# A change to a kernel

A Trainium2 kernel in Tile for eight cores. Each change is traced through the code before it is run; then its result is given, and at the end why.

## The inputs

From the reference program:

~~~python
kernel_name = 'mk_hybrid_d1_jaxref_r8_991441'
~~~

The reference program's inputs, by name, type and shape, before any split over the cores:

~~~text
L0_attn_a_x: bfloat16 [8, 512, 128]
L0_attn_a_Wq: bfloat16 [128, 128]
L0_attn_a_bq: bfloat16 [128]
L0_attn_a_Wk: bfloat16 [128, 128]
L0_attn_a_bk: bfloat16 [128]
L0_attn_a_Wv: bfloat16 [128, 128]
L0_attn_a_bv: bfloat16 [128]
L0_attn_a_Wo: bfloat16 [128, 128]
L0_attn_a_bo: bfloat16 [128]
L0_attn_b_head_mask: bfloat16 [16]
L0_attn_b_qkv_w: bfloat16 [384, 128]
L0_attn_b_qkv_b: bfloat16 [384]
L0_attn_b_fc_w: bfloat16 [128, 128]
L0_attn_b_fc_b: bfloat16 [128]
L0_ffn_router_scale: bfloat16 [128]
L0_ffn_router_w: bfloat16 [128, 8]
L0_ffn_gating_w: bfloat16 [8, 2, 256, 128]
L0_ffn_linear_w: bfloat16 [8, 256, 128]
L0_ffn_per_expert_scale: bfloat16 [8]
~~~

## The kernel

This version passes the check below. Lines that stand in the diff are not repeated here, as marked.

~~~python
import numpy as np
import ml_dtypes
from concourse import mybir
import concourse.bass as bass
BF = mybir.dt.bfloat16
F32 = mybir.dt.float32
FR = mybir.dt.float32r
H = mybir.dt.float16
I32 = mybir.dt.int32
U32 = mybir.dt.uint32
A = mybir.AluOpType
AF = mybir.ActivationFunctionType
AX = mybir.AxisListType
PSUM = bass.MemoryType.PSUM
ACT = mybir.EngineType.Activation
def input_shard_spec():
    return {"L0_attn_a_x": (("core_a", "core_b", "hbm"), None, None)}
def _bf(a):
    return np.ascontiguousarray(a.astype(ml_dtypes.bfloat16))
def _tables():
    p = np.arange(128)
    ident = np.eye(128)
    stk = (p[:, None] % 32 == p[None, :] % 32) * 1.0
    bmask = (p[:, None] // 32 == p[None, :] // 32) * 1.0
    gsel = np.zeros((128, 4, 16))
    for kt in range(4):
        gsel[p, kt, 4 * kt + p // 32] = 1.0
    rowm = (p[:, None] % 32 // 8 == np.arange(4)[None, :]) * 1.0
    iota = np.tile(np.arange(8.0), (128, 1))
    main = np.concatenate([ident, stk, bmask, gsel.reshape(128, 64), rowm, iota], axis=1)
    gselT = gsel.transpose(2, 1, 0).reshape(16, 512)
    sel8 = np.zeros((16, 8, 128))
    for e in range(8):
        sel8[e, e, :] = 1.0
    small = np.concatenate([gselT, sel8.reshape(16, 1024)], axis=1)
    return _bf(main), _bf(small)
def kernel(tc, ins, outs):
    nc = tc.nc
    out = outs[0]
    x = ins["L0_attn_a_x"]
    t_main, t_small = _tables()
    d_main = nc.inline_tensor(t_main, name="tab_main")
    d_small = nc.inline_tensor(t_small, name="tab_small")
    V, S_, PE, G = nc.vector, nc.scalar, nc.tensor, nc.gpsimd
    with nc.allow_low_precision("bf16 operands"), tc.tile_pool(name="cs", bufs=1) as cs, tc.tile_pool(
        name="sb", bufs=2
# ... lines 47 to 53 stand in the diff
        def misc(shape, dt, name):
            return pm.tile(shape, dt, name=name, tag="misc")
        cache = {}
        def T(name, shape, dt):
            if name not in cache:
                cache[name] = cs.tile(shape, dt, name=name)
            return cache[name]
        def bcast(ap, n):
# ... lines 62 to 67 stand in the diff
        nc.scalar.dma_start_transpose(out=wT[:, 0, :], in_=ins["L0_attn_a_Wq"][:, :])
        nc.scalar.dma_start_transpose(out=wT[:, 1, :], in_=ins["L0_attn_a_Wk"][:, :])
        tabm = cs.tile([128, t_main.shape[1]], BF, name="tabm")
        nc.gpsimd.dma_start(out=tabm[:], in_=d_main[:])
        bqc = cs.tile([128, 1], BF, name="bqc")
        nc.sync.dma_start(out=bqc[:], in_=ins["L0_attn_a_bq"].rearrange("(p o) -> p o", o=1))
        wo = cs.tile([128, 128], BF, name="wo")
        nc.sync.dma_start(out=wo[:], in_=ins["L0_attn_a_Wo"][:, :])
        S_.preload_act_table_set("natural_log_exp_and_others")
        nc.scalar.dma_start_transpose(out=wT[:, 2, :], in_=ins["L0_attn_a_Wv"][:, :])
        tabs = cs.tile([16, t_small.shape[1]], BF, name="tabs")
        nc.gpsimd.dma_start(out=tabs[:], in_=d_small[:])
        bvc = cs.tile([128, 1], BF, name="bvc")
        nc.sync.dma_start(out=bvc[:], in_=ins["L0_attn_a_bv"].rearrange("(p o) -> p o", o=1))
        rows = cs.tile([1, 1024], BF, name="rows")
        o_bo, o_qb, o_fb, o_hm, o_pe = 256, 384, 768, 896, 912
        def row_load(off, n):
# ... lines 85 to 101 stand in the diff
        row_load(o_fb, "attn_b_fc_b")
        row_load(o_hm, "attn_b_head_mask")
        qkvT = cs.tile([128, 384], BF, name="qkvT")
        nc.sync.dma_start_transpose(out=qkvT[:], in_=ins["L0_attn_b_qkv_w"][:, :])
        fcT = cs.tile([128, 128], BF, name="fcT")
        nc.sync.dma_start_transpose(out=fcT[:], in_=ins["L0_attn_b_fc_w"][:, :])
        ident = tabm[:, 0:128]
        stk = tabm[:, 128:256]
        bmask = tabm[:, 256:384]
        ones = cs.tile([1, 128], BF, name="ones")
        V.memset(ones[:], 1.0)
        mhalf = cs.tile([128, 4], F32, name="mhalf")
        V.memset(mhalf[:], -0.5)
        econst = cs.tile([128, 4], F32, name="econst")
        V.memset(econst[:], 2.718281828459045)
        id32 = cs.tile([128, 128], F32, name="id32")
        G.tensor_copy(out=id32[:], in_=ident)
        gself = cs.tile([128, 64], FR, name="gself")
        G.tensor_copy(out=gself[:], in_=tabm[:, 384:448])
        gsel = lambda kt: gself[:, 16 * kt : 16 * kt + 16]
        gselT = cs.tile([16, 512], FR, name="gselT")
        G.tensor_copy(out=gselT[:], in_=tabs[:, 0:512])
        idh = cs.tile([128, 128], H, name="idh")
        G.tensor_copy(out=idh[:], in_=ident)
        rowm = cs.tile([128, 4], F32, name="rowm")
        iota = cs.tile([128, 8], F32, name="iota")
        def ln_norm(xs, n, tag, want_rms=False, act=False):
            st = sb.tile([128, n, 6], F32, name="st", tag="st" + tag)
            mv = sb.tile([128, n, 2], F32, name="mv", tag="mv" + tag)
            ve = sb.tile([128, n], F32, name="ve", tag="ve" + tag)
            rs = sb.tile([128, n], F32, name="rs", tag="rs" + tag)
            xn = sb.tile([128, n, 128], F32, name="xn", tag="xn" + tag)
            for t in range(n):
                V.bn_stats(st[:, t, :], xs[:, t, :])
            for t in range(n):
                V.bn_aggr(mv[:, t, :], st[:, t, :])
            V.tensor_scalar(ve[:], mv[:, :, 1], 1e-5, None, A.add)
            if act:
                lv = sb.tile([128, n], F32, name="lv", tag="lv" + tag)
                S_.activation(lv[:], ve[:], AF.Ln)
                S_.activation(rs[:], lv[:], AF.Exp, scale=-0.5)
            else:
                G.tensor_tensor(rs[:], ve[:], mhalf[:, 0:n], A.pow)
            for t in range(n):
                V.tensor_scalar(xn[:, t, :], xs[:, t, :], mv[:, t, 0:1], rs[:, t : t + 1], A.subtract, A.mult)
            rms = None
            if want_rms:
                r2 = sb.tile([128, n], F32, name="r2", tag="r2" + tag)
                rms = sb.tile([128, n], F32, name="rms", tag="rms" + tag)
                V.tensor_tensor(r2[:], rs[:], rs[:], A.mult)
                V.tensor_tensor(r2[:], r2[:], mv[:, :, 1], A.mult)
                V.tensor_scalar(r2[:], r2[:], 1e-6, None, A.add)
                G.tensor_tensor(rms[:], r2[:], mhalf[:, 0:n], A.pow)
            return xn, rms
        def transposed(xn, n, ps):
# ... lines 157 to 169 stand in the diff
                PE.transpose(pt[:, 512 * h + 128 * t : 512 * h + 128 * t + 128], xn[:, 2 * h + t, :], id32[:])
        xTr = [cs.tile([128, 256], FR, name="xTr%d" % h) for h in range(2)]
# ... lines 172 to 177 stand in the diff
            PE.matmul(pg[:, 512 * h : 512 * h + 256], lhsT=AW[:], rhs=xTr[h][:], start=True, stop=True)
# ... lines 179 to 185 stand in the diff
                PE.matmul(ps[:, 256 * kt : 256 * kt + 256], lhsT=xTr[kt // 2][:, 128 * (kt % 2) : 128 * (kt % 2) + 128], rhs=gT[h][:], start=True, stop=True)
# ... lines 187 to 198 stand in the diff
            lnD = cs.tile([16, 256], F32, name="lnD%d" % h)
# ... lines 200 to 224 stand in the diff
        G.tensor_scalar(pes[:], bb[:, 128:136], 1.0 / 64.0, None, A.mult)
        rwf = cs.tile([128, 8], F32, name="rwf")
        rscf = cs.tile([128, 1], F32, name="rscf")
        G.tensor_copy(out=rscf[:], in_=rsc[:])
# ... lines 229 to 235 stand in the diff
            for kt in range(4):
                PE.matmul(ppf, lhsT=stk, rhs=W[:, kt, :], start=(kt == 0), stop=False)
            for i in range(2):
# ... lines 239 to 244 stand in the diff
                    PE.matmul(py[64 * i : 64 * i + 64, t, :], lhsT=PTm[:, i, t:128:2], rhs=vA[:, 2 * h + i, :], start=True, stop=True)
# ... lines 246 to 251 stand in the diff
            V.tensor_copy(out=xT[:], in_=pt[:])
            x32 = T("x32" + tag, [128, 256], F32)
            if x32_act is None:
                V.tensor_copy(out=x32[:], in_=pt[:])
            else:
                x32_act.append(lambda: S_.copy(x32[:], pt[:]))
            return xT, x32, rms
        def router(x32, rms, tag, late=False):
            pl = misc([128, 2, 8], F32, "pl")
            for t in range(2):
                PE.matmul(pl[:, t, :], lhsT=x32[:, 128 * t : 128 * t + 128], rhs=rwf[:], start=True, stop=True)
            l = pl
            m8 = sb.tile([128, 2, 8], F32, name="m8", tag="m8")
            i8 = sb.tile([128, 2, 8], U32, name="i8", tag="i8")
            for t in range(2):
                V.max(m8[:, t, :], l[:, t, :])
            d = sb.tile([128, 2], F32, name="d", tag="d")
            V.tensor_tensor(d[:], m8[:, :, 1], m8[:, :, 0], A.subtract)
            V.tensor_tensor(d[:], d[:], rms[:], A.mult)
            e2 = sb.tile([128, 2], F32, name="e2", tag="e2")
            G.tensor_tensor(e2[:], econst[:, 0:2], d[:], A.pow)
            for t in range(2):
                V.max_index(i8[:, t, :], m8[:, t, :], l[:, t, :])
            i8f = sb.tile([128, 2, 2], F32, name="i8f", tag="i8f")
            V.tensor_copy(out=i8f[:], in_=i8[:, :, 0:2])
            mk = sb.tile([128, 2, 2, 8], F32, name="mk", tag="mk")
            for k in range(2):
                V.tensor_tensor(mk[:, k], bcast(iota[:], 2), bcast_in(i8f[:, :, k], 8), A.is_equal)
                V.tensor_tensor(mk[:, k], mk[:, k], bcast(pes[:], 2), A.mult)
            r12 = sb.tile([128, 2, 2], F32, name="r12", tag="r12")
            V.tensor_scalar(r12[:, 1], e2[:], 1.0, None, A.add)
            V.reciprocal(r12[:, 0], r12[:, 1])
            V.tensor_tensor(r12[:, 1], r12[:, 0], e2[:], A.mult)
            for k in range(2):
                V.tensor_tensor(mk[:, k], mk[:, k], bcast_in(r12[:, k], 8), A.mult)
            cb = sb.tile([128, 2, 8], H, name="cb", tag="cb")
            V.tensor_tensor(cb[:], mk[:, 0], mk[:, 1], A.add)
            cl = sb.tile([128, 2, 4], F32, name="cl", tag="cl")
# ... lines 290 to 301 stand in the diff
                self.gs, self.xs, self.ps = {}, {}, {}
                self.n = 0
                self.stop = 31
            def gate0(self, pr):
                p0 = big("p0")
                for ee in range(2):
                    for hh in range(2):
                        PE.matmul(p0[:, 512 * ee + 256 * hh : 512 * ee + 256 * hh + 256], lhsT=gwT[:, 2 * pr + ee, 0, 128 * hh : 128 * hh + 128], rhs=self.xT[:], start=True, stop=True)
                g = ep.tile([128, 1024], H, name="g", tag="g", bufs=8)
                S_.activation(g[:], p0[:], AF.Gelu_apprx_tanh)
                self.gs[pr] = g
            def scale(self, q, cT, act):
                pcb = big("pcb")
                for ee in range(4):
                    e = 4 * q + ee
                    PE.matmul(pcb[:, 256 * ee : 256 * ee + 256], lhsT=tabs[0:8, 512 + 128 * e : 640 + 128 * e], rhs=cT[:], start=True, stop=True)
                x_ = ep.tile([128, 4, 256], H, name="xs", tag="xs", bufs=4)
                if act:
                    cs_ = ep.tile([128, 4, 256], H, name="cbs", tag="cbs", bufs=2)
                    S_.copy(cs_[:].rearrange("p a b -> p (a b)"), pcb[:])
                    V.tensor_tensor(x_[:], bcast(self.xT[:], 4), cs_[:], A.mult)
# ... lines 323 to 328 stand in the diff
                    e = 2 * pr + ee
                    rhs = self.xT[:] if late else self.xs[e // 4][:, e % 4, :]
                    for hh in range(2):
                        PE.matmul(p1[:, 512 * ee + 256 * hh : 512 * ee + 256 * hh + 256], lhsT=gwT[:, e, 1, 128 * hh : 128 * hh + 128], rhs=rhs, start=True, stop=True)
                if hold:
                    s = ep.tile([128, 1024], H, name="p1s", tag="p1s", bufs=4)
                    V.tensor_copy(out=s[:], in_=p1[:])
                    self.ps[pr] = s
                else:
                    self.ps[pr] = p1
            def late(self, pr):
                if pr == 0:
                    self.py = big("py")
                    self.stop = 15
                h = ep.tile([128, 1024], H, name="h", tag="h", bufs=4)
                V.scalar_tensor_tensor(h[:], self.ps[pr][:], 1.0 / 64.0, self.gs[pr][:], A.mult, A.mult)
                for ee in range(2):
                    for t in range(2):
                        o = 512 * t + 128 * (2 * pr + ee)
                        for hh in range(2):
                            PE.matmul(
                                self.py[:, o : o + 128],
                                lhsT=h[:, 512 * ee + 256 * hh + 128 * t : 512 * ee + 256 * hh + 128 * t + 128],
                                rhs=lw[:, 2 * pr + ee, hh, :],
                                start=(hh == 0),
                                stop=(hh == 1),
                            )
            def combine(self, xin, cl):
                r = sb.tile([128, 2, 128], F32, name="lc", tag="lc")
                for e in range(4):
                    for t in range(2):
                        o = 512 * t + 128 * e
                        V.scalar_tensor_tensor(r[:, t, :], self.py[:, o : o + 128], cl[:, t, e : e + 1], xin[:, t, :] if e == 0 else r[:, t, :], A.mult, A.add)
                return r
            def down(self, pr):
                if self.n == 0:
                    self.acc = pa.tile([128, 2, 128], F32, name="acc", tag="acc")
                h = ep.tile([128, 1024], H, name="h", tag="h", bufs=4)
                V.tensor_tensor(h[:], self.gs[pr][:], self.ps[pr][:], A.mult)
                for ee in range(2):
                    for hh in range(2):
                        for t in range(2):
                            PE.matmul(
                                self.acc[:, t, :],
                                lhsT=h[:, 512 * ee + 256 * hh + 128 * t : 512 * ee + 256 * hh + 128 * t + 128],
                                rhs=lw[:, 2 * pr + ee, hh, :],
                                start=(self.n == 0),
                                stop=(self.n == self.stop),
                                skip_group_check=True,
                            )
                            self.n += 1
            def finish(self, xin, xout):
                V.scalar_tensor_tensor(xout[:], self.acc[:], 64.0, xin[:], A.mult, A.add)
        x3 = [cs.tile([128, 2, 128], F32, name="x3_%d" % h) for h in range(2)]
        x3b = [cs.tile([128, 2, 128], F32, name="x3b_%d" % h) for h in range(2)]
        qT = [cs.tile([128, 256], H, name="qT%d" % h) for h in range(2)]
        km = [cs.tile([128, 4, 256], H, name="km%d" % h) for h in range(2)]
        vB = [cs.tile([128, 2, 16, 9], H, name="vB%d" % h) for h in range(2)]
        cols = cs.tile([128, 8], F32, name="cols")
        fcb = cs.tile([128, 128], F32, name="fcb")
        qkvv = cs.tile([128, 3, 128], BF, name="qkvv")
        def b_consts():
            for h in range(2):
                G.memset(vB[h][:], 1.0)
            G.tensor_copy(out=rowm[:], in_=tabm[:, 448:452])
            for c in range(3):
                G.tensor_copy(out=qkvv[:, c].rearrange("d (h r) -> d h r", r=8), in_=qkvT[:].rearrange("d (h c r) -> d c h r", c=3, r=8)[:, c])
            qbv = rows[:, o_qb : o_qb + 384].rearrange("o (h c r) -> o c h r", c=3, r=8)
            qbr = cs.tile([1, 4, 128], BF, name="qbr")
            for c in range(3):
                G.tensor_copy(out=qbr[:, c].rearrange("o (h r) -> o h r", r=8), in_=qbv[:, c])
            G.tensor_copy(out=qbr[:, 3].rearrange("o (h r) -> o h r", r=8), in_=bcast_in(rows[:, o_hm : o_hm + 16], 8))
            pc = misc([128, 512], F32, "pc")
            for c in range(4):
                PE.matmul(pc[:, 2 + c : 3 + c], lhsT=qbr[:, c, :], rhs=ones[:, 0:1], start=True, stop=True)
            PE.matmul(pc[:, 128:256], lhsT=ones[:], rhs=rows[:, o_fb : o_fb + 128], start=True, stop=True)
# ... lines 405 to 417 stand in the diff
            for t in range(2):
                PE.matmul(pq[:, 512 + 128 * t : 640 + 128 * t], lhsT=xT[:, 128 * t : 128 * t + 128], rhs=qkvv[:, 2], start=True, stop=True)
            V.tensor_scalar(qT[h][:], pq[:, 0:256], cols[:, 2:3], cols[:, 6:7], A.add, A.mult)
            kT = sb.tile([128, 256], H, name="kT", tag="kT")
            V.tensor_scalar(kT[:], pq[:, 256:512], cols[:, 3:4], cols[:, 5:6], A.add, A.mult)
            for i in range(4):
# ... lines 424 to 477 stand in the diff
            V.tensor_tensor(x4[hq][:], x3b[hq][:], pf[:], A.add)
        z = [cs.tile([128, 2, 128], BF, name="z%d" % h) for h in range(2)]
        every = [cs.tile([128, 8, 256], BF, name="every%d" % h) for h in range(2)]
        def gather(h):
            with tc.collective(replica_groups=[list(range(8))], shared_outs=[every[h][:]], sems=1) as cc:
                (recv,) = cc.sems
                cc.remote_dma_broadcast_einops(every[h][:], z[h][:].rearrange("p a b -> p (a b)"), remote_sem=recv, repeat="R p f -> S p R f")
                cc.wait_inc(recv, 16, acquire=[every[h][:]])
            for r in range(0, 8, 4):
# ... lines 487 to 576 stand in the diff
        gather(0)
        m1.gate0(1)
        m1.gate1(1, late=True)
        m1.late(0)
# ... lines 581 to 586 stand in the diff
            m1.gate1(pr)
            m1.down(pr)
        m1.finish(lc, z[1])
        gather(1)
~~~

## The check

Each version is built for the chip and then run in the instruction-level simulator with its race detector on. The run must end, and the outputs must be finite and agree with the reference within bounds. A version can fail by a data race, a semaphore race, a deadlock, NaN or inf, wrong values, a read of memory that it has not written, or a refusal by the build. The simulator fills memory that was never written with NaN and refuses most reads of bytes that still belong to an earlier tile. Tile gives a tile its slot at its first write; tiles of one tag take their slots in the order in which the code first writes them, while other ready work may be reordered; a deadlock over slots is found when the kernel is built.

## Change 1, to the kernel above

~~~diff
--- before.py
+++ after.py
@@ -47,7 +47,7 @@
     ) as sb, tc.tile_pool(name="ep", bufs=6) as ep, tc.tile_pool(name="pb", bufs=3, space=PSUM) as pb, tc.tile_pool(
         name="pa", bufs=1, space=PSUM
     ) as pa, tc.tile_pool(name="pm", bufs=1, space=PSUM) as pm, tc.manual_schedule(
-        engines={ACT, mybir.EngineType.SP}
+        engines={ACT, mybir.EngineType.SP, mybir.EngineType.PE}
     ):
         def big(name):
             return pb.tile([128, 1024], F32, name=name, tag="big")
@@ -62,6 +62,12 @@
             return ap.unsqueeze(1).to_broadcast([ap.shape[0], n, ap.shape[1]])
         def bcast_in(ap, n):
             return ap.unsqueeze(len(ap.shape)).to_broadcast(list(ap.shape) + [n])
+        zer = cs.tile([128, 512], BF, name="zer")
+        V.memset(zer[:], 0.0)
+        def warm(n, w=512):
+            p = big("wm")
+            for _ in range(n):
+                PE.matmul(p[:, 0:w], lhsT=zer[:, 0:128], rhs=zer[:, 0:w], start=True, stop=True)
         xa = cs.tile([128, 4, 128], BF, name="xa")
         nc.sync.dma_start(out=xa[:], in_=x[0].rearrange("(t p) d -> p t d", p=128))
         wT = cs.tile([128, 3, 128], BF, name="wT")
@@ -85,17 +91,17 @@
             src = ins["L0_" + n][:]
             nc.sync.dma_start(out=rows[:, off : off + src.shape[0]], in_=src.rearrange("(o n) -> o n", o=1))
         row_load(o_bo, "attn_a_bo")
+        row_load(o_pe, "ffn_per_expert_scale")
         xr = cs.tile([128, 2, 2, 128], BF, name="xr")
         nc.sync.dma_start(out=xr[:], in_=x[0].rearrange("(h p t) d -> p h t d", h=2, t=2))
+        rw0 = cs.tile([128, 8], BF, name="rw0")
+        nc.sync.dma_start(out=rw0[:], in_=ins["L0_ffn_router_w"][:, :])
+        rsc = cs.tile([128, 1], BF, name="rsc")
+        nc.sync.dma_start(out=rsc[:], in_=ins["L0_ffn_router_scale"].rearrange("(p o) -> p o", o=1))
         gwT = cs.tile([128, 8, 2, 256], BF, name="gwT")
         nc.sync.dma_start_transpose(
             out=gwT[:].rearrange("p e g h -> p (e g h)"), in_=ins["L0_ffn_gating_w"].rearrange("e g h d -> (e g h) d")
         )
-        row_load(o_pe, "ffn_per_expert_scale")
-        rw0 = cs.tile([128, 8], BF, name="rw0")
-        nc.sync.dma_start(out=rw0[:], in_=ins["L0_ffn_router_w"][:, :])
-        rsc = cs.tile([128, 1], BF, name="rsc")
-        nc.sync.dma_start(out=rsc[:], in_=ins["L0_ffn_router_scale"].rearrange("(p o) -> p o", o=1))
         lw = cs.tile([128, 8, 2, 128], BF, name="lw")
         nc.sync.dma_start(out=lw[:], in_=ins["L0_ffn_linear_w"].rearrange("e (k p) d -> p e k d", p=128))
         row_load(o_qb, "attn_b_qkv_b")
@@ -157,13 +163,15 @@
             for t in range(n):
                 PE.transpose(ps[:, 128 * t : 128 * t + 128], xn[:, t, :], id32[:])
         xn, _ = ln_norm(xa, 4, "a", act=True)
+        warm(14)
         pw = misc([128, 512], F32, "pw")
         PE.matmul(pw[:, 0:128], lhsT=wT[:, 0, :], rhs=wT[:, 1, :], start=True, stop=True)
         PE.matmul(pw[:, 256:257], lhsT=wT[:, 1, :], rhs=bqc[:], start=True, stop=True)
         AW = cs.tile([128, 128], FR, name="AW")
-        V.tensor_copy(out=AW[:], in_=pw[:, 0:128])
+        S_.copy(AW[:], pw[:, 0:128])
         u = cs.tile([128, 1], F32, name="u")
-        V.tensor_copy(out=u[:], in_=pw[:, 256:257])
+        S_.copy(u[:], pw[:, 256:257])
+        warm(4)
         pt = big("ptA")
         for h in range(2):
             for t in range(2):
@@ -172,6 +180,7 @@
         x32a = cs.tile([128, 2, 256], F32, name="x32a")
         V.tensor_copy(out=xTr[0][:], in_=pt[:, 0:256])
         S_.copy(xTr[1][:], pt[:, 512:768])
+        warm(1)
         gT = [cs.tile([128, 256], FR, name="gT%d" % h) for h in range(2)]
         pg = big("pg")
         for h in range(2):
@@ -179,7 +188,18 @@
         V.tensor_scalar(gT[0][:], pg[:, 0:256], u[:], None, A.add)
         S_.activation(gT[1][:], pg[:, 512:768], AF.Identity, bias=u[:])
         V.tensor_copy(out=x32a[:], in_=pt[:].rearrange("p (h c) -> p h c", h=2)[:, :, 0:256])
-        Es = []
+        pw2 = misc([128, 512], F32, "pw2")
+        bv16 = cs.tile([128, 1], BF, name="bv16")
+        G.tensor_scalar(bv16[:], bvc[:], 16.0, None, A.mult)
+        PE.matmul(pw2[:, 0:128], lhsT=wT[:, 2, :], rhs=wo[:], start=True, stop=True)
+        PE.matmul(pw2[:, 128:256], lhsT=bvc[:].to_broadcast([128, 128]), rhs=wo[:], start=True, stop=False)
+        PE.matmul(pw2[:, 128:256], lhsT=bv16[:].to_broadcast([128, 128]), rhs=wo[:], start=False, stop=False)
+        PE.matmul(pw2[:, 128:256], lhsT=ones[:], rhs=rows[:, o_bo : o_bo + 128], start=False, stop=True)
+        PE.matmul(pw2[:, 256:264], lhsT=ones[:], rhs=rows[:, o_pe : o_pe + 8], start=True, stop=True)
+        Wvo = cs.tile([128, 128], F32, name="Wvo")
+        bb = cs.tile([128, 136], F32, name="bb")
+        S_.copy(Wvo[:], pw2[:, 0:128])
+        Es, Ws = [], []
         for h in range(2):
             ps = big("psA")
             for kt in range(4):
@@ -187,12 +207,12 @@
             E = cs.tile([128, 4, 256], FR, name="EA%d" % h)
             S_.activation(E[:].rearrange("p a b -> p (a b)"), ps[:], AF.Exp, scale=float(128.0 ** -0.5))
             Es.append(E)
-        PE.matmul(pw[:, 128:256], lhsT=wT[:, 2, :], rhs=wo[:], start=True, stop=True)
-        Wvo = cs.tile([128, 128], F32, name="Wvo")
-        S_.copy(Wvo[:], pw[:, 128:256])
-        vA = cs.tile([128, 4, 128], F32, name="vA")
-        Ws = []
-        for h in range(2):
+        V.tensor_copy(out=bb[:], in_=pw2[:, 128:264])
+        pv = big("pv")
+        def pv_mm(ts):
+            for t in ts:
+                PE.matmul(pv[:, 128 * t : 128 * t + 128], lhsT=x32a[:, t // 2, 128 * (t % 2) : 128 * (t % 2) + 128], rhs=Wvo[:], start=True, stop=True)
+        def denom(h):
             pd = misc([16, 256], F32, "pd")
             for kt in range(4):
                 PE.matmul(pd[:], lhsT=gsel(kt), rhs=Es[h][:, kt, :], start=(kt == 0), stop=(kt == 3))
@@ -200,25 +220,23 @@
             S_.activation(lnD[:], pd[:], AF.Ln)
             R = cs.tile([16, 256], FR, name="R%d" % h)
             S_.activation(R[:], lnD[:], AF.Exp, scale=-1.0)
+            return R
+        def weights(h, R):
             pr = big("prA")
             for kt in range(4):
                 PE.matmul(pr[:, 256 * kt : 256 * kt + 256], lhsT=gselT[:, 128 * kt : 128 * kt + 128], rhs=R[:], start=True, stop=True)
             W = cs.tile([128, 4, 256], H, name="WA%d" % h)
             V.tensor_tensor(W[:].rearrange("p a b -> p (a b)"), Es[h][:].rearrange("p a b -> p (a b)"), pr[:], A.mult)
             Ws.append(W)
-        pv = big("pv")
-        for t in range(4):
-            PE.matmul(pv[:, 128 * t : 128 * t + 128], lhsT=x32a[:, t // 2, 128 * (t % 2) : 128 * (t % 2) + 128], rhs=Wvo[:], start=True, stop=True)
+        vA = cs.tile([128, 4, 128], F32, name="vA")
+        pv_mm((0,))
+        R0 = denom(0)
+        pv_mm((1, 2))
+        R1 = denom(1)
+        weights(0, R0)
+        pv_mm((3,))
         S_.copy(vA[:].rearrange("p a b -> p (a b)"), pv[:, 0:512])
-        pbias = misc([128, 512], F32, "pbias")
-        bv16 = cs.tile([128, 1], BF, name="bv16")
-        G.tensor_scalar(bv16[:], bvc[:], 16.0, None, A.mult)
-        PE.matmul(pbias[:, 0:128], lhsT=bvc[:].to_broadcast([128, 128]), rhs=wo[:], start=True, stop=False)
-        PE.matmul(pbias[:, 0:128], lhsT=bv16[:].to_broadcast([128, 128]), rhs=wo[:], start=False, stop=False)
-        PE.matmul(pbias[:, 0:128], lhsT=ones[:], rhs=rows[:, o_bo : o_bo + 128], start=False, stop=True)
-        PE.matmul(pbias[:, 128:136], lhsT=ones[:], rhs=rows[:, o_pe : o_pe + 8], start=True, stop=True)
-        bb = cs.tile([128, 136], F32, name="bb")
-        S_.copy(bb[:], pbias[:, 0:136])
+        weights(1, R1)
         xrb = cs.tile([128, 2, 2, 128], F32, name="xrb")
         G.tensor_tensor(xrb[:].rearrange("p h t d -> p (h t) d"), xr[:].rearrange("p h t d -> p (h t) d"), bcast(bb[:, 0:128], 4), A.add)
         pes = cs.tile([128, 8], F32, name="pes")
@@ -229,7 +247,7 @@
         G.tensor_scalar(rwf[:], rw0[:], rscf[:], float(128.0 ** -0.5), A.mult, A.mult)
         G.tensor_copy(out=iota[:], in_=tabm[:, 452:460])
         x2 = [cs.tile([128, 2, 128], F32, name="x2_%d" % h) for h in range(2)]
-        def a_out(h):
+        def a_pool(h):
             W = Ws[h]
             pp = pa.tile([128, 2, 128], F32, name="pp", tag="acc")
             ppf = pp[:].rearrange("p a b -> p (a b)")
@@ -239,6 +257,8 @@
                 PE.matmul(pp[:, i, :], lhsT=ident, rhs=W[:, 2 * h + i, 128 * i : 128 * i + 128], start=False, stop=(i == 1))
             PTm = T("PTm%d" % h, [128, 2, 128], F32)
             V.tensor_tensor(PTm[:], pp[:], bcast(bmask, 2), A.mult)
+            return PTm
+        def a_out(h, PTm):
             py = misc([128, 2, 128], F32, "py")
             for t in range(2):
                 for i in range(2):
@@ -246,6 +266,8 @@
             V.tensor_tensor(x2[h][:], xrb[:, h], py[:], A.add)
         def ffn_ln(xin, tag, act=False, x32_act=None):
             xn, rms = ln_norm(xin, 2, tag, True, act)
+            return lambda: ffn_tr(xn, rms, tag, x32_act)
+        def ffn_tr(xn, rms, tag, x32_act):
             pt = misc([128, 256], F32, "ptf")
             transposed(xn, 2, pt)
             xT = T("xT" + tag, [128, 256], H)
@@ -290,12 +312,14 @@
             if late:
                 V.tensor_tensor(cl[:], mk[:, 0, :, 0:4], mk[:, 1, :, 0:4], A.add)
                 V.tensor_scalar(cl[:], cl[:], 4096.0, None, A.mult)
+            return cl, lambda: router_t(cb, tag)
+        def router_t(cb, tag):
             pct = misc([8, 256], H, "pct")
             for t in range(2):
                 PE.transpose(pct[:, 128 * t : 128 * t + 128], cb[:, t, :], idh[:])
             cT = T("cT" + tag, [8, 256], H)
             V.tensor_copy(out=cT[:], in_=pct[:])
-            return cT, cl
+            return cT
         class Main:
             def __init__(self, xT, tag):
                 self.xT, self.tag = xT, tag
@@ -323,6 +347,16 @@
                 else:
                     V.tensor_tensor(x_[:], bcast(self.xT[:], 4), pcb[:].rearrange("p (a b) -> p a b", a=4), A.mult)
                 self.xs[q] = x_
+            def scale_m(self, q, cT):
+                pcb = misc([128, 512], F32, "pcbm")
+                for ee in range(2):
+                    e = 2 * q + ee
+                    PE.matmul(pcb[:, 256 * ee : 256 * ee + 256], lhsT=tabs[0:8, 512 + 128 * e : 640 + 128 * e], rhs=cT[:], start=True, stop=True)
+                if q % 2 == 0:
+                    self.xs[q // 2] = ep.tile([128, 4, 256], H, name="xs", tag="xs", bufs=4)
+                x_ = self.xs[q // 2]
+                o = 2 * (q % 2)
+                V.tensor_tensor(x_[:, o : o + 2, :], bcast(self.xT[:], 2), pcb[:].rearrange("p (a b) -> p a b", a=2), A.mult)
             def gate1(self, pr, hold=False, late=False):
                 p1 = big("p1")
                 for ee in range(2):
@@ -405,13 +439,17 @@
             V.tensor_copy(out=cols[:, 2:6], in_=pc[:, 2:6])
             V.tensor_copy(out=fcb[:], in_=pc[:, 128:256])
             G.tensor_scalar(cols[:, 6:7], cols[:, 5:6], float(8.0 ** -0.5), None, A.mult)
-        def qkv_half(h):
+        def qkv_ln(h):
             xn, _ = ln_norm(x3[h], 2, "q")
             G.tensor_tensor(x3b[h][:], x3[h][:], bcast(fcb[:], 2), A.add)
+            return xn
+        def qkv_tr(h, xn):
             pt = misc([128, 256], F32, "ptq")
             transposed(xn, 2, pt)
             xT = T("xTq%d" % h, [128, 256], H)
             V.tensor_copy(out=xT[:], in_=pt[:])
+            return xT
+        def qkv_mm(h, xT):
             pq = big("pq")
             PE.matmul(pq[:, 0:256], lhsT=qkvv[:, 0], rhs=xT[:], start=True, stop=True)
             PE.matmul(pq[:, 256:512], lhsT=qkvv[:, 1], rhs=xT[:], start=True, stop=True)
@@ -424,54 +462,61 @@
                 V.tensor_scalar(km[h][:, i, :], kT[:], rowm[:, i : i + 1], None, A.mult)
             V.tensor_copy(out=vB[h][:, :, :, 0:8], in_=pq[:, 512:768].rearrange("p (t h r) -> p t h r", t=2, r=8))
         x4 = [cs.tile([128, 2, 128], F32, name="x4_%d" % h) for h in range(2)]
-        def b_half(hq, res):
-            av = pa.tile([128, 2, 16, 9], F32, name="av", tag="acc")
-            first = True
-            for kt in range(4):
-                kh, kk = kt // 2, kt % 2
-                for gp in range(2):
-                    for ip in range(2):
-                        ps = big("psB")
-                        for i in range(2):
-                            for g in range(2):
-                                gg = 2 * gp + g
-                                PE.matmul(
-                                    ps[:, 512 * g + 256 * i : 512 * g + 256 * i + 256],
-                                    lhsT=km[kh][32 * gg : 32 * gg + 32, 2 * ip + i, 128 * kk : 128 * kk + 128],
-                                    rhs=qT[hq][32 * gg : 32 * gg + 32, :],
-                                    start=True,
-                                    stop=True,
-                                )
-                        E = ep.tile([128, 2, 2, 256], BF, name="EB", tag="EB")
-                        S_.activation(E[:].rearrange("p a b c -> p (a b c)"), ps[:], AF.Exp)
-                        for g in range(2):
-                            for i in range(2):
-                                hd = 4 * (2 * gp + g) + 2 * ip + i
-                                for qt in range(2):
-                                    last = kt == 3 and gp == 1 and ip == 1 and g == 1 and i == 1 and qt == 1
-                                    PE.matmul(
-                                        av[:, qt, hd, :],
-                                        lhsT=E[:, g, i, 128 * qt : 128 * qt + 128],
-                                        rhs=vB[kh][:, kk, hd, :],
-                                        start=first,
-                                        stop=last,
-                                        skip_group_check=True,
-                                    )
-                                    first = False
-                        yield
+        units = [(hq, kt, gp, ip) for hq in range(2) for kt in range(4) for gp in range(2) for ip in range(2)]
+        EB, AVT = {}, {}
+        def b_s(u):
+            hq, kt, gp, ip = units[u]
+            kh, kk = kt // 2, kt % 2
+            ps = big("psB")
+            for i in range(2):
+                for g in range(2):
+                    gg = 2 * gp + g
+                    PE.matmul(
+                        ps[:, 512 * g + 256 * i : 512 * g + 256 * i + 256],
+                        lhsT=km[kh][32 * gg : 32 * gg + 32, 2 * ip + i, 128 * kk : 128 * kk + 128],
+                        rhs=qT[hq][32 * gg : 32 * gg + 32, :],
+                        start=True,
+                        stop=True,
+                    )
+            E = ep.tile([128, 2, 2, 256], BF, name="EB", tag="EB", bufs=6)
+            S_.activation(E[:].rearrange("p a b c -> p (a b c)"), ps[:], AF.Exp)
+            EB[u] = E
+        def b_av(u):
+            hq, kt, gp, ip = units[u]
+            kh, kk = kt // 2, kt % 2
+            if u % 16 == 0:
+                AVT[hq] = pa.tile([128, 2, 16, 9], F32, name="av", tag="acc")
+            av = AVT[hq]
+            n = 0
+            for g in range(2):
+                for i in range(2):
+                    hd = 4 * (2 * gp + g) + 2 * ip + i
+                    for qt in range(2):
+                        PE.matmul(
+                            av[:, qt, hd, :],
+                            lhsT=EB[u][:, g, i, 128 * qt : 128 * qt + 128],
+                            rhs=vB[kh][:, kk, hd, :],
+                            start=(u % 16 == 0 and n == 0),
+                            stop=(u % 16 == 15 and n == 7),
+                            skip_group_check=True,
+                        )
+                        n += 1
+        def b_norm(hq):
+            av = AVT[hq]
             rec = sb.tile([128, 2, 16], F32, name="rec", tag="rec")
             V.reciprocal(rec[:], av[:, :, :, 8])
             on = sb.tile([128, 2, 16, 8], H, name="on", tag="on")
             for qt in range(2):
                 V.tensor_tensor(on[:, qt], av[:, qt, :, 0:8], bcast_in(rec[:, qt, :], 8), A.mult)
-            res.append(on)
-            yield
+            return on
         def b_out(hq, on):
             pot = misc([128, 256], H, "pot")
             for qt in range(2):
                 PE.transpose(pot[:, 128 * qt : 128 * qt + 128], on[:, qt].rearrange("p h r -> p (h r)"), idh[:])
             oT = sb.tile([128, 256], H, name="oT", tag="oT")
             V.tensor_scalar(oT[:], pot[:], cols[:, 4:5], cols[:, 5:6], A.add, A.mult)
+            return oT
+        def b_fc(hq, oT):
             pf = misc([128, 2, 128], F32, "pf")
             for qt in range(2):
                 PE.matmul(pf[:, qt, :], lhsT=oT[:, 128 * qt : 128 * qt + 128], rhs=fcT[:], start=True, stop=True)
@@ -487,90 +532,114 @@
                 nc.sync.dma_start(
                     out=out[r : r + 4].rearrange("r (h p t) d -> h p r (t d)", h=2, t=2)[h], in_=every[h][:, r : r + 4, :]
                 )
-        def steps(g, n):
-            for _ in range(n):
-                next(g)
-        a_out(0)
         act_q = []
+        P0 = a_pool(0)
+        P1 = a_pool(1)
+        a_out(0, P0)
         f0 = ffn_ln(x2[0], "f0", act=True, x32_act=act_q)
+        a_out(1, P1)
+        f1 = ffn_ln(x2[1], "f1", x32_act=act_q)
         S_.preload_act_table_set("gelu_apprx_tanh_and_others")
+        warm(6)
+        xTf0, x32f0, rms0 = f0()
         act_q.pop()()
-        m0 = Main(f0[0], "f0")
+        warm(3)
+        m0 = Main(xTf0, "f0")
         m0.gate0(0)
-        c0, cl0 = router(f0[1], f0[2], "f0", late=True)
-        a_out(1)
+        cl0, rt0 = router(x32f0, rms0, "f0", late=True)
         m0.gate1(0, late=True)
         m0.gate0(1)
-        f1 = ffn_ln(x2[1], "f1", x32_act=act_q)
         m0.gate1(1, late=True)
+        xTf1, x32f1, rms1 = f1()
         m0.gate0(2)
+        act_q.pop()()
         m0.late(0)
-        act_q.pop()()
+        _, rt1 = router(x32f1, rms1, "f1")
         m0.gate0(3)
+        c0 = rt0()
         m0.late(1)
         m0.scale(1, c0, True)
-        c1, _ = router(f1[1], f1[2], "f1")
+        m1 = Main(xTf1, "f1")
+        m1.gate0(0)
+        c1 = rt1()
         lc = m0.combine(x2[0], cl0)
-        m1 = Main(f1[0], "f1")
-        m1.gate0(0)
-        for pr in range(2, 4):
-            m0.gate1(pr)
-            m0.down(pr)
+        b_consts()
+        m0.gate1(2)
+        m1.gate0(1)
+        m0.gate1(3)
+        m0.down(2)
+        m1.scale(0, c1, True)
+        m0.down(3)
         m0.finish(lc, x3[0])
-        m1.scale(0, c1, True)
-        b_consts()
-        m1.gate0(1)
-        qkv_half(0)
+        xq0 = qkv_ln(0)
+        m1.gate0(2)
         m1.gate1(0)
         m1.scale(1, c1, True)
-        m1.gate0(2)
+        m1.gate1(1)
         m1.down(0)
-        m1.gate1(1)
         m1.gate0(3)
+        S_.preload_act_table_set("exp_and_others")
+        xTq0 = qkv_tr(0, xq0)
         m1.down(1)
-        S_.preload_act_table_set("exp_and_others")
-        r0, r1 = [], []
-        b0 = b_half(0, r0)
-        b1 = b_half(1, r1)
+        qkv_mm(0, xTq0)
         m1.gate1(2)
+        m1.gate1(3)
         m1.down(2)
-        m1.gate1(3)
         m1.down(3)
         m1.finish(x2[1], x3[1])
-        steps(b0, 2)
-        qkv_half(1)
-        steps(b0, 15)
-        steps(b1, 1)
-        b_out(0, r0[0])
-        steps(b1, 2)
-        g0 = ffn_ln(x4[0], "g0")
-        steps(b1, 3)
-        c0, _ = router(g0[1], g0[2], "g0")
-        m0 = Main(g0[0], "g0")
-        steps(b1, 6)
-        m0.scale(0, c0, False)
-        steps(b1, 1)
-        m0.scale(1, c0, False)
-        steps(b1, 1)
-        m0.gate1(0, hold=True)
-        steps(b1, 3)
-        b_out(1, r1[0])
-        S_.preload_act_table_set("gelu_apprx_tanh_and_others")
-        g1 = ffn_ln(x4[1], "g1", x32_act=act_q)
-        m0.gate0(0)
-        m0.gate1(1, hold=True)
+        xq1 = qkv_ln(1)
+        st = {}
+        def fill(u):
+            if u == 1:
+                st["xq"] = qkv_tr(1, xq1)
+            elif u == 2:
+                qkv_mm(1, st["xq"])
+            elif u == 15:
+                st["on"] = b_norm(0)
+            elif u == 16:
+                st["oT"] = b_out(0, st["on"])
+            elif u == 17:
+                b_fc(0, st["oT"])
+                st["f"] = ffn_ln(x4[0], "g0")
+            elif u == 20:
+                st["g0"] = st["f"]()
+            elif u == 21:
+                _, st["rt"] = router(st["g0"][1], st["g0"][2], "g0")
+            elif u == 25:
+                st["c0"] = st["rt"]()
+                st["m0"] = Main(st["g0"][0], "g0")
+            elif u in (26, 27, 28, 29):
+                st["m0"].scale_m(u - 26, st["c0"])
+        b_s(0)
+        b_s(1)
+        for u in range(32):
+            if u + 2 < 32:
+                b_s(u + 2)
+            if u == 31:
+                S_.preload_act_table_set("gelu_apprx_tanh_and_others")
+                m0 = st["m0"]
+                m0.gate0(0)
+                m0.gate1(0)
+            b_av(u)
+            fill(u)
+        on1 = b_norm(1)
         m0.gate0(1)
-        m0.gate1(2, hold=True)
+        oT1 = b_out(1, on1)
+        m0.gate1(1)
+        b_fc(1, oT1)
+        f1 = ffn_ln(x4[1], "g1", x32_act=act_q)
+        m0.gate0(2)
         m0.down(0)
-        m0.gate0(2)
-        m0.gate1(3, hold=True)
+        m0.gate1(2)
         m0.down(1)
         m0.gate0(3)
+        xTg1, x32g1, rms1 = f1()
         act_q.pop()()
+        m0.gate1(3)
         m0.down(2)
-        m1 = Main(g1[0], "g1")
+        m1 = Main(xTg1, "g1")
         m1.gate0(0)
-        c1, cl1 = router(g1[1], g1[2], "g1", late=True)
+        cl1, rt1 = router(x32g1, rms1, "g1", late=True)
         m1.gate1(0, late=True)
         m0.down(3)
         m0.finish(x4[0], z[0])
@@ -581,6 +650,7 @@
         m1.gate0(2)
         m1.late(1)
         m1.gate0(3)
+        c1 = rt1()
         m1.scale(1, c1, False)
         lc = m1.combine(x4[1], cl1)
         for pr in range(2, 4):
~~~

### Trace

1. The diff, hunk by hunk.
- `manual_schedule` gains PE, so TensorE now follows code order.
- New `zer` [128,512] BF, and `warm`, which writes `big` tiles that nobody reads.
- SP loads reordered: `row_load(o_pe…)`, `rw0` and `rsc` go before the `gwT` transpose.
- Head: warms added; `AW` and `u` copied on ACT; new misc tile `pw2` takes over the Wvo product and `pbias`; `bb` copied on V.
- `denom`, `weights` and `pv_mm` interleaved; `a_out` split into `a_pool`/`a_out`.
- `ffn_ln`, `router` and `qkv_half` split into early and late parts.
- New `scale_m` (misc tile); `b_half` replaced by `units`, `b_s`, `b_av`, `b_norm`; `b_fc` split off.
- New main order; `hold=True` gone; `c1 = rt1()` in the tail.

2. PSUM space. `big` is 1024 fp32 = 4 KiB = 2 banks, times 3 = 6; `pa` 1, `pm` 1; total 8 of 8. `pw2` and `pcbm` are 512 fp32, one bank. `av` is 288 fp32, 1152 bytes. All fit.

3. Warm tiles. `V.memset(zer[:], 0.0)` covers all 512 columns before any read. Output is 512 fp32, one bank. First trips over `big`: wm→s0, wm→s1, ptA→s2, wm→s0, pg→s1. A warm tile's only accessor is PE, so its release follows its matmuls. No reader is missing.

4. The head on misc: pw, pw2, pd0, pd1. pw's readers are the two `S_.copy` lines, before pw2's first write. pw2's are `S_.copy(Wvo…)` and `V.tensor_copy(out=bb[:], in_=pw2[:, 128:264])`, both in code before pd0. Could ACT block PE? ACT order is AW, u, xTr[1], gT[1], Wvo, E0, E1, lnD0, R0, lnD1, R1, vA; each needs only PE work coded earlier. `bb` gets 136 columns: 128 of bias, 8 of pes, as `bb[:, 128:136]` expects. `rows[:, o_pe…]` is loaded, and `ones` and `bv16` are written, before the matmuls that read them.

5. Accumulation in pw2. `start=True` at 0:128 closes; 128:256 runs start, middle, stop with no other start between; 256:264 follows. The Trainium skill's PSUM page states that a first matmul clears the written-bits of its whole bank on the quadrants it writes, not the data. No group is open when another starts, so no sum is lost.

6. pv. Its four matmuls each start and stop in disjoint columns, with pd and prA between, which lie in other tiles. vA is copied after t=3. During weights(0), pv holds one slot and prA another; psA0 and psA1 are freed by E0 and E1. No slot is missing.

7. Attention output. pp0 and pp1 share the single `acc` slot: pp0 is freed by `V.tensor_tensor(PTm[:], pp[:]…)`, which needs no later PE work. py0 and py1 share misc in turn, each freed by x2.

8. First FFN, with PE in order: does any `big` request wait on work coded after it? p1_0 and p1_1 are held by `gate1(0/1, late=True)`; `gate0(2)` takes the third slot, freed by its Gelu. `late(0)`: V reads p1_0 into h; py takes a free slot. Held then: py, p1_1. `gate0(3)` takes the third. `late(1)` frees p1_1; scale(1) and m1.gate0(0) have room. `combine` frees py. Next, p1_2, p0, p1_3; `down(2)` frees p1_2 before `m1.scale(0…)`. Closed.

9. misc there: ptf0, pl0, ptf1, pl1, pct0, pct1, pc. ptf0's ACT reader is `act_q.pop()()`, issued after `f0()` and before the first Gelu. ptf1's ACT copy follows `gate0(2)`'s Gelu, whose matmuls precede it on PE. The list holds one entry at each pop because `ffn_tr` appends at the call. pl is freed by V's max and max_index. `cb` has two buffers: rt0 reads f0's after f1's is made, and a third comes only at g0.

10. m0's second half: `late(0)` set stop = 15; down(2) gives n 0..7 and down(3) 8..15. Only n=0 starts; at n=1 the bits for t=1 are clear, so it overwrites. m1 runs 0..31. Its acc waits for `m0.finish`, a V op that needs only earlier PE work.

11. qkv and block B. `qkv_tr(0)` needs x3[0] and `b_consts`; both coded earlier. With pq and p1_2/p1_3 the three slots fill; V frees pq through qT, kT and vB. Then b_s(0), b_s(1).
Trip u=0: b_s(2), then b_av(0), whose `acc` waits on `m1.finish`. u=1: b_s(3), b_av(1), qkv_tr(1). u=2: b_s(4), b_av(2), qkv_mm(1). km[1] and vB[1] are first needed at unit 8, and b_s(8) is issued in trip 6. qT[1] is needed at unit 16, issued in trip 14. No read comes before its write.

12. Trip 15: b_av(15) stops the group (n=7), then `b_norm(0)` reads av. Trip 16: `b_av` asks for acc, freed by that V work. At most three EB tiles are live, of 6. In `b_s`, the two row tiles gg of a unit write banks 512·g apart, so two row tiles do not meet in one bank; the next user of the slot waits for the Exp.

13. Fills: 16 b_out, 17 b_fc and ffn_ln, 20 transposes, 21 router, 25 cT, 26–29 scale_m. q=0,1 write xs[0][0:2] and [2:4]; q=2,3 write xs[1]; `gate1` reads `xs[e//4][:, e%4]`, e = 2q+ee, which matches. xs tiles: the fifth reuses the first's slot, whose readers m0.gate1(2) and (3) are long issued.

14. Trip 31: the gelu preload comes after the last Exp, which b_s(31) issued in trip 29. gate1(0) reads xs[0], complete since trip 27. Down(0)'s acc waits on `b_norm(1)`, coded before it. Slots: p1_0, p0, p1_1, then gate0(2), down(0) frees p1_0 for gate1(2); later p1_2, p0, p1_3, down(2). Without `hold`, V reads one PSUM operand, `self.ps[pr]`, with gs in SBUF: legal.

15. Tail: p1_3 of m0 and p1_0 of m1 held, down(3) frees the former. Then gate0(1), gate1(1), late(0), as in step 8. `c1 = rt1()` precedes `m1.scale(1, c1, False)`, and pl is free by then. Lines between are left out and not judged.

16. Loads: rw0, rsc and the pe row move earlier on the SP queue; each has its own destination and Tile orders its readers.

17. Weighing. No slot cycle, early read or broken group was found. The riskiest access is `b_av(16)`'s reuse of the only `acc` slot under fixed PE order; `st["on"] = b_norm(0)` at u == 15 closes it. The forecast is a pass, with some doubt left for unprinted lines and the builder's handling of fixed PE order.

Verdict before the run: it passes the check (chance of passing: 80 in 100).

### Result

The version passed the check.

## Why change 1 passed

A near version read memory that it had not written, or went out of bounds:

~~~text
concourse.bass_interp.WorkerFailure: Worker process crashed during simulation: 1 (exit code 1), 2 (exit code 1), 3 (exit code 1), 4 (exit code 1), 5 (exit code 1), 6 (exit code 1), 7 (exit code 1), 8 (exit code 1)
Worker 1 raised RuntimeError: Attempt to read data for sbuf tensor fcb_324 (id: 73) accessed memory that's uninitialized
(The other workers' errors are in this exception's `raised`, and on stderr.)
~~~

From that version to this one:

~~~diff
--- before.py
+++ after.py
@@ -564,4 +564,5 @@
         c1 = rt1()
         lc = m0.combine(x2[0], cl0)
+        b_consts()
         m0.gate1(2)
         m1.gate0(1)
@@ -572,5 +573,4 @@
         m0.finish(lc, x3[0])
         xq0 = qkv_ln(0)
-        b_consts()
         m1.gate0(2)
         m1.gate1(0)
~~~

The weak spot is the split of `qkv_half` together with the move of `b_consts()`. `qkv_ln(h)` contains `G.tensor_tensor(x3b[h][:], x3[h][:], bcast(fcb[:], 2), A.add)`, and the only printed writer of `fcb` is `V.tensor_copy(out=fcb[:], in_=pc[:, 128:256])` inside `b_consts`. So `b_consts()` must be traced before `xq0 = qkv_ln(0)`, not merely before `qkv_mm(0, xTq0)`, which reads `qkvv` and `cols`. This version calls it right after `lc = m0.combine(x2[0], cl0)`, so the add depends on the copy.

The near version called `b_consts()` just after `xq0 = qkv_ln(0)`. Its message names `fcb_324` as read while uninitialized. The one move between the versions leaves the `x3b[0]` add as the reader: `fcb` is read only in `qkv_ln`, and only `qkv_ln(0)` is traced before `b_consts()` there. `qkvv` and `cols` were still written before their reads.

The rule, from the code's dataflow and the message, is that dependencies follow the order in which accesses are traced: a read traced first has no writer to wait for, and the later write is ordered only after it. On a chip, not run, the add would take whatever bytes SBUF held into `x3b[0]` and so into `x4[0]`. The kernel before the change was protected by `b_consts()` preceding `qkv_half(0)`.

The trace in hindsight. The forecast was right, but the trace reached the deciding order only in part. Step 11 is false about `b_consts` in "`qkv_tr(0)` needs x3[0] and `b_consts`": `qkv_tr` only transposes `xn` with `id32` and copies it into `xT`. The needs lie in `qkv_ln`, which reads `x3` and `fcb`, and in `qkv_mm`, which reads `qkvv`, `cols` and `rowm`. By that wording the near version would also have been cleared. "Both coded earlier" is true of this version.

Step 17 named reuse of the `acc` slot as the riskiest access; the `fcb` read was never named. Recounting the slots, the `xs` tiles and units 8, 16 and 31 agrees with the trace. The pass settles the doubt about fixed PE order for the simulator. Steps 15 and 17 are also false in calling lines left out or unprinted: every omitted range of the listing stands in the diff, so the tail could have been judged.

To carry over. When a helper is split and its constant setup is moved, list each piece's own reads, side computations such as the `x3b` add included, and check that the setup call is traced before the first piece that reads it.
